# A change to a kernel

A Trainium2 kernel in raw Bass. Each change is traced through the code before it is run; then its result is given, and at the end why.

## The inputs

From the reference program:

~~~python
kernel_name = 'mk_gnn_resnorm_d4_gnn_r32_1004f0'
~~~

The reference program's inputs, by name, type and shape:

~~~text
x: float32 [10000, 512]
src: int32 [5000]
dst: int32 [5000]
edge_weight: float32 [5000]
L0_gnn_W_self: float32 [512, 512]
L0_gnn_b_self: float32 [512]
L0_gnn_W_neigh: float32 [512, 512]
L0_gnn_b_neigh: float32 [512]
L0_gnn_ln_gamma: float32 [512]
L0_gnn_ln_beta: float32 [512]
L1_gnn_self_w: float32 [512, 512]
L1_gnn_self_b: float32 [512]
L1_gnn_neigh_w: float32 [512, 512]
L1_gnn_neigh_b: float32 [512]
L2_gnn_weight: float32 [512, 512]
L3_gnn_W: float32 [512, 1536]
~~~

## The kernel

This version passes the check below. Parts that the changes do not touch are left out, as marked.

~~~python
from contextlib import ExitStack
import concourse.bass as bass
from concourse import mybir
F32 = mybir.dt.float32
F32R = mybir.dt.float32r
BF16 = mybir.dt.bfloat16
I32 = mybir.dt.int32
ALU = mybir.AluOpType
ACT = mybir.ActivationFunctionType
AX_X = mybir.AxisListType.X
P = 128
UNROLL = 4
# ... lines 13 to 15 left out
        self.slot = offset % UNROLL
        self.half = offset % 2
    def times(self, size, add=0):
# ... lines 19 to 24 left out
    def has(self, back):
        return not isinstance(self.loop, int) or self.offset >= back
class Count:
    def __init__(self, sem, per=1):
        self.sem, self.per, self.base = sem, per, 0
    def upto(self, tile, back=0):
        return tile.times(self.per, self.base + self.per * (1 - back))
    def all(self, n):
        return self.base + self.per * n
    def close(self, n):
        self.base += self.per * n
class Slots:
    def __init__(self, sems):
        self.sems, self.bases = sems, [0] * UNROLL
    def sem(self, tile):
        return self.sems[tile.slot]
# ... lines 41 to 44 left out
    def close(self, n):
        self.bases = [v for _, v in self.used(n)]
def in_steps(eng, n, stages):
    deepest = max(lag for lag, _ in stages)
    first = -(-(deepest + UNROLL) // UNROLL)
    last = n // UNROLL
    def straight(steps):
        for s in steps:
            for lag, stage in stages:
                if 0 <= s - lag < n:
                    stage(Tile(0, s - lag))
    if last - first < 2:
        straight(range(n + deepest))
        return
    straight(range(first * UNROLL))
    with eng.Fori(first, last) as i:
        for j in range(UNROLL):
            for lag, stage in stages:
                stage(Tile(i, j - lag))
    straight(range(last * UNROLL, n + deepest))
def build(nc, x, src, dst, edge_weight, w_self0, b_self0, w_neigh0, b_neigh0, gamma, beta,
          w_self1, b_self1, w_neigh1, b_neigh1, w_neigh2, w_qkv, out):
    N, D = x.shape
    E = src.shape[0]
    DC = D // P
    NT = -(-N // P)
    NREST = N - (NT - 1) * P
    ET = -(-E // P)
    EP = ET * P
    ER = E // ET
    HEADS = 8
    FH = D // HEADS
    PAD_NODE = NT * P - 1
    NOWHERE = 4 * EP
    EPS = 1e-5
    BIG = 3.0e38
    assert ER * ET == E and ER <= P and PAD_NODE >= N and D == DC * P and NT <= P and NT * P < 32768
# ... lines 82 to 88 stand in the diff
        def sb(name, shape, dt, where=ctx):
            return where.enter_context(nc.sbuf_tensor(name, shape, dt))
        def pb(name, shape, dt, where):
            return where.enter_context(nc.psum_tensor(name, shape, dt))
        def sem(name):
            return ctx.enter_context(nc.semaphore(name))
# ... lines 95 to 102 left out
        node_idx = sb("node_idx", [P, NT], I32)
# ... lines 104 to 107 left out
        pool_steps = sem("pool_steps")
# ... lines 109 to 112 left out
        def weight_split_steps(where, jobs):
# ... lines 114 to 116 left out
            def load(sp):
                for k, (w, _) in enumerate(jobs):
                    sp.dma_start(stage[:, k], w.rearrange("(c p) n -> p c n", p=P)).then_inc(weight_landed, 16)
            def high(act):
                act.wait_ge(weight_landed, 16 * (base + len(jobs)))
                for k, (_, slot) in enumerate(jobs):
                    nc.scalar.activation(w_hi[slot][:], stage[:, k], ACT.Copy).then_inc(weight_hi_done, 1)
            def low(dve):
# ... lines 125 to 129 left out
        with ExitStack() as ph:
# ... lines 131 to 161 left out
            junk = sb("junk_prep", [P, 3, P], F32, ph)
# ... lines 163 to 172 left out
            p_misc = pb("p_misc", [P, 512], F32, ph)
# ... lines 174 to 198 left out
            rows_in = sem("rows_in")
# ... lines 200 to 204 left out
            def _(sp):
# ... lines 206 to 209 left out
                sp.dma_start(src_all_i[:], src.partition_broadcast(P)).then_inc(edges_in, 16)
# ... lines 211 to 225 left out
                sp.dma_start(same_run[:], same_run_row[0, :].partition_broadcast(P)).then_inc(rows_in, 16)
                sp.wait_ge(rows_in, 16)
            @block.gpsimd
            def _(pool):
                nc.gpsimd.iota(iota_i[:], [[1, P]], base=0, channel_multiplier=0).then_inc(iotas, 1)
                nc.gpsimd.iota(iota_part_i[:], [[0, 1]], base=0, channel_multiplier=1).then_inc(iotas, 1)
                def pick(t):
# ... lines 233 to 240 left out
                    pool.sem_inc(pool_steps, 1)
# ... lines 242 to 246 left out
            def _(act):
# ... lines 248 to 255 left out
            def _(dve):
# ... lines 257 to 290 left out
                def add_hist(t):
# ... lines 292 to 294 left out
                    nc.vector.tensor_tensor(hist[:, bass.ds(t.times(P, P), P)], p_hist[t.half][:],
                                            hist[:, bass.ds(t.times(P), P)], ALU.add).then_inc(hist_sum.sem, 1)
                in_steps(dve, ET, [(0, one_hot), (2, add_hist)])
                total = hist[:, ET * P:(ET + 1) * P]
                dve.wait_ge(hist_sum.sem, hist_sum.all(ET))
# ... lines 300 to 311 left out
                def make_table(t):
                    if t.has(2):
                        dve.wait_ge(looked.sem, looked.upto(t, 2))
                    nc.vector.tensor_tensor(table[:, t.half, 0:P], base[:], hist[:, bass.ds(t.times(P), P)],
                                            ALU.add).then_inc(table_done.sem, 1)
                def rank(t):
# ... lines 318 to 321 left out
                    nc.vector.scalar_tensor_tensor(junk[:, 0, :], same.rearrange("p q o -> p (q o)"), rec[:, column, 0],
                                                   earlier[:], ALU.is_equal, ALU.mult, accum_out=rank_b[:, column])
                    at = bass.ds(t.times(P), P)
                    dve.wait_ge(looked.sem, looked.upto(t))
                    nc.vector.scalar_tensor_tensor(junk[:, 1, :], p_look[t.half][:, 0:P], 1.0, hot_lo[:, at],
                                                   ALU.mult, ALU.mult, accum_out=rank_a[:, column])
                    nc.vector.scalar_tensor_tensor(junk[:, 2, :], p_look[t.half][:, P:2 * P], 1.0, hot_lo[:, at],
                                                   ALU.mult, ALU.mult, accum_out=rec[:, column, 3])\
                        .then_inc(ranked.sem, 1)
                in_steps(dve, ET, [(0, make_table), (2, rank)])
                dve.wait_ge(ranked.sem, ranked.all(ET))
# ... lines 333 to 339 stand in the diff
                    .then_inc(rows_ready, 1)
                nc.vector.tensor_copy(src_t[:], back[:, 1:P + 1, 0]).then_inc(rows_ready, 1)
                for f in range(3):
                    last = nc.vector.tensor_copy(col_t[:, f, :], back[:, 1:P + 1, f + 1])
                last.then_inc(rows_ready, 1)
                dve.wait_ge(cols_mm, 1)
                nc.vector.tensor_copy(src_at[:], p_misc[:, 256:256 + ET])
                nc.vector.tensor_scalar(src_idx[:], p_misc[:, 256:256 + ET], float(N - 1), None, ALU.min)
                nc.vector.tensor_copy(dst_idx[:], p_misc[:, 256 + ET:256 + 2 * ET])
                nc.vector.tensor_copy(weight_at[:], p_misc[:, 256 + 2 * ET:256 + 3 * ET])
                link(nc.vector.tensor_scalar(invdeg_at[:], p_misc[:, 256 + 3 * ET:256 + 4 * ET], 1.0, None, ALU.max))
                nc.vector.reciprocal(invdeg_at[:], invdeg_at[:]).then_inc(cols_ready, 1)
            @block.tensor
            def _(pe):
# ... lines 354 to 380 left out
                nc.tensor.transpose(p_misc[:, 128:256], last_pos[:], ident[:]).then_inc(nodes_mm, 1)
# ... lines 382 to 386 left out
        gathered = slots("gathered")
        gathered2 = slots("gathered2")
        index_picked = Count(sem("index_picked"))
        scaled = Count(sem("scaled"))
        turned = Count(sem("turned"))
        summed = Count(sem("summed"))
        high_done = Count(sem("high_done"))
        low_done = Count(sem("low_done"))
        product_done = Count(sem("product_done"))
        rows_done = Count(sem("rows_done"))
# ... lines 397 to 402 stand in the diff
        y_done = Count(sem("y_done"))
        x_plus_beta = Count(sem("x_plus_beta"))
        scaled_gamma = Count(sem("scaled_gamma"))
        y2_done = Count(sem("y2_done"))
        class Norm:
            def __init__(self, name):
                self.mean = Count(sem(f"{name}_mean"))
                self.squares = Count(sem(f"{name}_squares"))
                self.std = Count(sem(f"{name}_std"))
                self.rstd = Count(sem(f"{name}_rstd"))
                self.scale = Count(sem(f"{name}_scale"))
                self.applied = Count(sem(f"{name}_applied"))
            def close(self, n):
                for count in (self.mean, self.squares, self.std, self.rstd, self.scale, self.applied):
                    count.close(n)
        norm_inner = Norm("inner")
        norm_outer = Norm("outer")
        SUM, NEG_MEAN, SQUARES, STD, RSTD, SHIFT = range(6)
        def norm_steps(norm, y, y_ready, stats, junk, target, target_free):
            def mean(dve, t):
                dve.wait_ge(y_ready.sem, y_ready.upto(t))
                nc.vector.tensor_scalar(stats[:, t.slot, NEG_MEAN:NEG_MEAN + 1], stats[:, t.slot, SUM:SUM + 1],
                                        -1.0 / D, None, ALU.mult).then_inc(norm.mean.sem, 1)
            def squares(act, t):
                act.wait_ge(norm.mean.sem, norm.mean.upto(t))
                nc.scalar.activation(junk[:, t.half, :], y[:, t.slot, :], ACT.Square,
                                     bias=stats[:, t.slot, NEG_MEAN:NEG_MEAN + 1],
                                     accum_out=stats[:, t.slot, SQUARES:SQUARES + 1]).then_inc(norm.squares.sem, 1)
            def std(act, t):
# ... lines 432 to 441 stand in the diff
            def apply(act, t):
                act.wait_ge(norm.scale.sem, norm.scale.upto(t))
                target_free(act, t)
# ... lines 445 to 451 stand in the diff
            pool.wait_ge(index_picked.sem, index_picked.upto(t))
            pool.sem_inc(pool_steps, 1)
        def split_product(bank, hi, lo, slot, w_cols=slice(None)):
            for c in range(DC):
                for a, w in ((hi, w_hi), (hi, w_lo), (lo, w_hi)):
                    last = nc.tensor.matmul(bank, a[:, c, :], w[slot][:, c, w_cols],
# ... lines 458 to 460 left out
        def edge_phase(layer, x_dram, slot, biases, jobs):
            by_weight, by_degree = layer == 2, layer == 0
            with ExitStack() as ph:
                e = sb(f"e{layer}", [P, UNROLL, D], F32, ph)
                cur = sb(f"cur_e{layer}", [P, UNROLL], I32, ph)
                hi = sb(f"edge_hi{layer}", [P, 2, DC, P], F32R, ph)
                lo = sb(f"edge_lo{layer}", [P, 2, DC, P], F32R, ph)
                rows = sb(f"rows{layer}", [P, UNROLL, D], F32, ph)
                bias_in = sb(f"bias_in_e{layer}", [P, 2, D], F32, ph)
                bias = sb(f"bias_e{layer}", [P, D], F32, ph)
                turned_bank = [pb(f"pt_e{layer}{k}", [P, DC, P], F32, ph) for k in range(2)]
                sums = sb(f"sums{layer}", [P, 2, DC, P], F32, ph)
                product_bank = [pb(f"pp_e{layer}{k}", [P, D], F32, ph) for k in range(2)]
                w_load, w_high, w_low = weight_split_steps(ph, jobs)
                block = ph.enter_context(nc.Block())
                @block.sync
                def _(sp):
# ... lines 478 to 483 stand in the diff
                            .then_inc(rows_stored.sem(t), 16)
# ... lines 485 to 490 stand in the diff
                        if t.has(UNROLL):
                            pool.wait_ge(turned.sem, turned.upto(t, UNROLL))
                        pick_index(pool, cur, dst_idx, t)
                        nc.gpsimd.indirect_dma_start(
                            e[:, t.slot, :], None, x_dram,
                            bass.IndirectOffsetOnAxis(ap=cur[:, t.slot:t.slot + 1], axis=0))\
                            .then_inc(gathered.sem(t), 16)
                    in_steps(pool, ET, [(0, gather)])
                @block.scalar
                def _(act):
                    w_high(act)
                    def weigh(t):
                        act.wait_ge(gathered.sem(t), gathered.landed(t))
                        nc.scalar.activation(e[:, t.slot, :], e[:, t.slot, :], ACT.Copy,
                                             scale=weight_at[:, bass.ds(t.times(1), 1)]).then_inc(scaled.sem, 1)
                    def high(t):
                        act.wait_ge(summed.sem, summed.upto(t))
                        if t.has(2):
                            act.wait_ge(product_done.sem, product_done.upto(t, 2))
                        nc.scalar.activation(hi[:, t.half], sums[:, t.half], ACT.Copy).then_inc(high_done.sem, 1)
                    def rows_out_plain(t):
                        act.wait_ge(product_done.sem, product_done.upto(t))
# ... lines 513 to 521 left out
                def _(dve):
                    if biases:
                        dve.wait_ge(consts_in.sem, consts_in.all(len(biases)))
                        nc.vector.tensor_tensor(bias[:], bias_in[:, 0, :], bias_in[:, 1, :], ALU.add)\
                            .then_inc(consts_made.sem, 1)
                    w_low(dve)
                    def run_sums(t):
                        dve.wait_ge(turned.sem, turned.upto(t))
                        if t.has(2):
                            dve.wait_ge(high_done.sem, high_done.upto(t, 2))
                            dve.wait_ge(low_done.sem, low_done.upto(t, 2))
# ... lines 533 to 540 left out
                    def low(t):
                        dve.wait_ge(high_done.sem, high_done.upto(t))
                        if t.has(2):
                            dve.wait_ge(product_done.sem, product_done.upto(t, 2))
                        nc.vector.tensor_tensor(lo[:, t.half], sums[:, t.half], hi[:, t.half].bitcast(F32),
                                                ALU.subtract).then_inc(low_done.sem, 1)
                    def rows_out_bias(t):
                        dve.wait_ge(product_done.sem, product_done.upto(t))
                        if t.has(UNROLL):
                            dve.wait_ge(rows_stored.sem(t), rows_stored.landed(t, 1))
                        if not t.has(1):
                            dve.wait_ge(consts_made.sem, consts_made.all(1))
                        factor = invdeg_at[:, bass.ds(t.times(1), 1)] if by_degree else 1.0
                        nc.vector.scalar_tensor_tensor(rows[:, t.slot, :], product_bank[t.half][:], factor, bias[:],
                                                       ALU.mult, ALU.add).then_inc(rows_done.sem, 1)
                    in_steps(dve, ET, [(0, run_sums), (1, low)] + ([] if by_weight else [(3, rows_out_bias)]))
                @block.tensor
                def _(pe):
                    def turn(t):
                        if by_weight:
                            pe.wait_ge(scaled.sem, scaled.upto(t))
                        else:
                            pe.wait_ge(gathered.sem(t), gathered.landed(t))
# ... lines 564 to 568 left out
                        last.then_inc(turned.sem, 1)
                    def product(t):
                        pe.wait_ge(low_done.sem, low_done.upto(t))
                        if t.has(2):
                            pe.wait_ge(rows_done.sem, rows_done.upto(t, 2))
                        split_product(product_bank[t.half][:], hi[:, t.half], lo[:, t.half], slot)\
                            .then_inc(product_done.sem, 1)
                    in_steps(pe, ET, [(0, turn), (2, product)])
            for count in (index_picked, turned, summed, high_done, low_done, product_done, rows_done):
                count.close(ET)
            for ring in (gathered, rows_stored):
                ring.close(ET)
            if by_weight:
                scaled.close(ET)
# ... lines 583 to 589 stand in the diff
                g = sb(f"g{layer}", [P, UNROLL, D], F32, ph)
                cur = sb(f"cur_n{layer}", [P, UNROLL], I32, ph)
                hi = sb(f"x_hi{layer}", [P, 2, DC, P], F32R, ph)
                lo = sb(f"x_lo{layer}", [P, 2, DC, P], F32R, ph)
                y = sb(f"y{layer}", [P, UNROLL, D], F32, ph)
# ... lines 595 to 632 stand in the diff
                            if inner:
                                sp.wait_ge(x_plus_beta.sem, x_plus_beta.upto(t, UNROLL))
                        n = NREST if isinstance(t.loop, int) and t.offset == NT - 1 else P
                        sp.dma_start(xs[0:n, t.slot, :], x_dram[bass.ds(t.times(P), n), :])\
# ... lines 637 to 649 stand in the diff
                def _(pool):
# ... lines 651 to 671 stand in the diff
                def _(act):
                    w_high(act)
                    def high(t):
                        act.wait_ge(turned.sem, turned.upto(t))
                        if t.has(2):
# ... lines 677 to 696 stand in the diff
                        if t.has(2):
# ... lines 698 to 728 stand in the diff
                    def turn(t):
                        pe.wait_ge(x_landed.sem(t), x_landed.landed(t))
                        if t.has(2):
                            pe.wait_ge(low_done.sem, low_done.upto(t, 2))
                        for c in range(DC):
                            last = nc.tensor.transpose(turned_bank[t.half][:, c, :], xs[:, t.slot, c * P:(c + 1) * P],
                                                       ident[:])
                        last.then_inc(turned.sem, 1)
                    def product(t):
                        pe.wait_ge(low_done.sem, low_done.upto(t))
                        if t.has(2):
                            pe.wait_ge(y_done.sem, y_done.upto(t, 2))
# ... lines 741 to 755 stand in the diff
            with ExitStack() as ph:
                xs = sb(f"x{layer}", [P, UNROLL, D], F32, ph)
                g = sb(f"g{layer}", [P, UNROLL, D], F32, ph)
                cur = sb(f"cur_n{layer}", [P, UNROLL], I32, ph)
                y = sb(f"y{layer}", [P, UNROLL, D], F32, ph)
                done = sb(f"done{layer}", [P, UNROLL, D], F32, ph)
                junk = sb(f"junk_n{layer}", [P, 2, D], F32, ph)
                stats = sb(f"stats{layer}", [P, UNROLL, 6], F32, ph)
                w_load, w_high, w_low = weight_split_steps(ph, jobs) if jobs else (None, None, None)
# ... lines 765 to 771 stand in the diff
                def _(sp):
                    def load(t):
                        n = NREST if isinstance(t.loop, int) and t.offset == NT - 1 else P
                        if t.has(UNROLL):
                            sp.wait_ge(y_done.sem, y_done.upto(t, UNROLL))
                        sp.dma_start(xs[0:n, t.slot, :], x_dram[bass.ds(t.times(P), n), :])\
                            .then_inc(x_landed.sem(t), 16)
                    def store(t):
                        n = NREST if isinstance(t.loop, int) and t.offset == NT - 1 else P
                        sp.wait_ge(norm_outer.applied.sem, norm_outer.applied.upto(t))
# ... lines 782 to 789 left out
                def _(pool):
                    def fetch(t):
                        if t.has(UNROLL):
                            pool.wait_ge(y_done.sem, y_done.upto(t, UNROLL))
                            pool.sem_inc(pool_steps, 1)
                        nc.gpsimd.memset(g[:, t.slot, :], 0.0).then_inc(filled.sem, 1)
                        pool.wait_ge(filled.sem, filled.upto(t))
                        pick_index(pool, cur, node_idx, t)
                        nc.gpsimd.indirect_dma_start(
                            g[:, t.slot, :], None, neigh_rows,
                            bass.IndirectOffsetOnAxis(ap=cur[:, t.slot:t.slot + 1], axis=0),
                            bounds_check=EP - 1, oob_is_err=False).then_inc(gathered.sem(t), 16)
                    in_steps(pool, NT, [(0, fetch)])
                @block.scalar
                def _(act):
                    if jobs:
                        w_high(act)
                    in_steps(act, NT, [(1, lambda t: squares(act, t)), (1, lambda t: std(act, t)),
                                       (3, lambda t: apply(act, t))])
                @block.vector
                def _(dve):
                    def residual(t):
                        dve.wait_ge(x_landed.sem(t), x_landed.landed(t))
                        dve.wait_ge(gathered.sem(t), gathered.landed(t))
                        if t.has(UNROLL):
                            dve.wait_ge(norm_outer.applied.sem, norm_outer.applied.upto(t, UNROLL))
                        nc.vector.scalar_tensor_tensor(
                            y[:, t.slot, :], xs[:, t.slot, :], 1.0, g[:, t.slot, :], ALU.mult, ALU.add,
# ... lines 818 to 824 stand in the diff
                ring.close(NT)
            norm_outer.close(NT)
        def attention(x_dram):
            with ExitStack() as keep:
                v_all = sb("v_all", [P, ET * D], F32, keep)
                scores = sb("scores", [P, ET * HEADS], F32, keep)
                exps = sb("exps", [P, ET * HEADS], F32, keep)
                query_product(x_dram, v_all, scores)
                softmax_terms(scores, exps)
                weighted_sums(v_all, exps)
        def query_product(x_dram, v_all, scores):
            with ExitStack() as ph:
                e = [sb(f"e_{side}", [P, UNROLL, D], F32, ph) for side in ("src", "dst")]
                cur = [sb(f"cur_{side}", [P, UNROLL], I32, ph) for side in ("src", "dst")]
# ... lines 839 to 854 left out
                def _(pool):
                    def gather(t):
                        if t.has(UNROLL):
                            pool.wait_ge(turned.sem, turned.upto(t, UNROLL))
                        for side in range(2):
                            nc.gpsimd.tensor_copy(cur[side][:, t.slot:t.slot + 1],
                                                  indices[side][:, bass.ds(t.times(1), 1)]).then_inc(picked.sem, 1)
                        pool.wait_ge(picked.sem, picked.upto(t))
                        pool.sem_inc(pool_steps, 1)
# ... lines 864 to 870 left out
                def _(act):
                    def high(t):
                        act.wait_ge(turned.sem, turned.upto(t))
                        if t.has(2):
                            act.wait_ge(product_done.sem, product_done.upto(t, 2))
                        for side in range(2):
                            last = nc.scalar.activation(hi[side][:, t.half], turned_bank[side][:], ACT.Copy)
                        last.then_inc(high_done.sem, 1)
                    def copy_q(t):
# ... lines 880 to 882 left out
                        nc.scalar.activation(q[:, t.half, :], banks["q"][t.half][:], ACT.Copy,
                                             scale=float(FH) ** -0.5).then_inc(q_copied.sem, 1)
                    def copy_v(t):
                        act.wait_ge(product_done.sem, product_done.upto(t))
# ... lines 887 to 890 left out
                def _(dve):
                    def low(t):
                        dve.wait_ge(high_done.sem, high_done.upto(t))
                        if t.has(2):
                            dve.wait_ge(product_done.sem, product_done.upto(t, 2))
# ... lines 896 to 898 left out
                        last.then_inc(low_done.sem, 1)
                    def score(t):
                        dve.wait_ge(product_done.sem, product_done.upto(t))
# ... lines 902 to 907 left out
                        nc.vector.tensor_reduce(scores[:, bass.ds(t.times(HEADS), HEADS)],
                                                qk[:, t.half, :].rearrange("p (h f) -> p h f", h=HEADS),
                                                AX_X, ALU.add).then_inc(scored.sem, 1)
                    in_steps(dve, ET, [(0, low), (2, score)])
                @block.tensor
                def _(pe):
                    def turn(t):
                        for side in range(2):
                            pe.wait_ge(landed[side].sem(t), landed[side].landed(t))
                        if t.has(1):
                            pe.wait_ge(low_done.sem, low_done.upto(t, 1))
# ... lines 919 to 922 left out
                        last.then_inc(turned.sem, 1)
                    def product(t):
                        pe.wait_ge(low_done.sem, low_done.upto(t))
# ... lines 926 to 932 left out
                        split_product(banks["v"][t.half][:], hi[1][:, t.half], lo[1][:, t.half], V_SLOT)\
                            .then_inc(product_done.sem, 1)
# ... lines 935 to 939 left out
        def softmax_terms(scores, exps):
            with ExitStack() as ph:
# ... lines 942 to 958 left out
                def _(pe):
# ... lines 960 to 973 left out
                def _(act):
# ... lines 975 to 981 left out
                def _(dve):
# ... lines 983 to 990 left out
                    nc.vector.tensor_tensor_scan(most[:, ::-1], penalty[:, EP:0:-1], most[:, ::-1], 0.0,
                                                 ALU.add, ALU.max).then_inc(most_steps, 1)
# ... lines 993 to 996 left out
        def weighted_sums(v_all, exps):
            with ExitStack() as ph:
# ... lines 999 to 1018 left out
                def _(sp):
                    sp.dma_start(sorted_src[:], sorted_src_row[0, :].partition_broadcast(P)).then_inc(src_row_in, 16)
                    def store(t):
# ... lines 1022 to 1028 left out
                def _(dve):
                    nc.vector.tensor_copy(only_last[:], ident[:, P - 1:P])
                    dve.wait_ge(src_row_in, 16)
                    def match(t):
# ... lines 1033 to 1038 left out
                        nc.vector.tensor_scalar(carry[:, t.half, :], mine, sorted_src[:, bass.ds(t.times(P), 1)],
                                                ident[:, P - 1:P], ALU.is_equal, ALU.mult).then_inc(matched.sem, 1)
                    def weigh(t):
                        terms = exps[:, bass.ds(t.times(HEADS), HEADS)].unsqueeze(2).to_broadcast([P, HEADS, FH])
                        nc.vector.tensor_tensor(ev[:, t.half, :].rearrange("p (h f) -> p h f", h=HEADS),
                                                v_all[:, bass.ds(t.times(D), D)].rearrange("p (h f) -> p h f", h=HEADS),
                                                terms, ALU.mult).then_inc(weighed.sem, 1)
                    def divide(t):
# ... lines 1047 to 1052 left out
                        nc.vector.reciprocal(den[:, t.half, :], den[:, t.half, :]).then_inc(den_done.sem, 1)
# ... lines 1054 to 1062 left out
                def _(pe):
# ... lines 1064 to 1075 left out
                    def carried(t):
                        if not t.has(1):
                            pe.sem_inc(totals_done.sem, 1)
# ... lines 1079 to 1086 left out
                def _(act):
# ... lines 1088 to 1090 left out
                        if t.has(2):
                            act.wait_ge(den_kept.sem, den_kept.upto(t, 2))
                        nc.scalar.activation(sums[:, t.half, 0:D], sum_bank[t.half][:], ACT.Copy)\
                            .then_inc(totals_copied.sem, 1)
                        nc.scalar.activation(sums[:, t.half, D:D + HEADS], den_bank[t.half][:], ACT.Copy)\
                            .then_inc(totals_copied.sem, 1)
                    in_steps(act, ET, [(0, copy_sums)])
# ... lines 1098 to 1107 stand in the diff
        residual_phase(3, values[2], out, [])
_INS = ["x", "src", "dst", "edge_weight", "L0_gnn_W_self", "L0_gnn_b_self", "L0_gnn_W_neigh", "L0_gnn_b_neigh",
        "L0_gnn_ln_gamma", "L0_gnn_ln_beta", "L1_gnn_self_w", "L1_gnn_self_b", "L1_gnn_neigh_w", "L1_gnn_neigh_b",
        "L2_gnn_weight", "L3_gnn_W"]
_TURNED = {"L0_gnn_W_self", "L0_gnn_W_neigh", "L1_gnn_self_w", "L1_gnn_neigh_w", "L2_gnn_weight"}
def kernel(**inputs):
# ... lines 1114 to 1128 left out
~~~

## The check

Each version is built for the chip and then run in the instruction-level simulator with its race detector on. The run must end, and the outputs must be finite and agree with the reference within bounds. A version can fail by a data race, a semaphore race, a deadlock, NaN or inf, wrong values, a read of memory that it has not written, or a refusal by the build. The simulator fills memory that was never written with NaN and refuses most reads of bytes that still belong to an earlier tile.

## Change 1, to the kernel above

~~~diff
--- before.py
+++ after.py
@@ -82,7 +82,7 @@
     records = nc.dram_tensor("records", [EP + 1, 4], F32, kind="Internal").ap()
     same_run_row = nc.dram_tensor("same_run_row", [1, EP], BF16, kind="Internal").ap()
     sorted_src_row = nc.dram_tensor("sorted_src_row", [1, EP + 1], F32, kind="Internal").ap()
-    neigh_rows = nc.dram_tensor("neigh_rows", [EP, D], F32, kind="Internal").ap()
+    neigh_rows = nc.dram_tensor("neigh_rows", [EP + 1, D], F32, kind="Internal").ap()
     values = [nc.dram_tensor(f"values{i}", [N, D], F32, kind="Internal").ap() for i in range(3)]
     ctx = ExitStack()
     with ctx:
@@ -333,7 +333,7 @@
                 nc.vector.scalar_tensor_tensor(rank_i[:], rank_a[:], 1.0, rank_b[:], ALU.add, ALU.add)\
                     .then_inc(ranks_ready, 1)
                 dve.wait_ge(nodes_mm, 1)
-                nc.vector.tensor_copy(node_idx[:], p_misc[:, 128:128 + NT])
+                nc.vector.tensor_scalar(node_idx[:], p_misc[:, 128:128 + NT], float(EP), None, ALU.min)
                 w_low(dve)
                 dve.wait_ge(back_in, 16 * (ET // 8))
                 nc.vector.tensor_tensor(same_t[:], back[:, 1:P + 1, 0], back[:, 0:P, 0], ALU.is_equal)\
@@ -397,6 +397,7 @@
         rows_stored = slots("rows_stored")
         consts_in = Count(sem("consts_in"), 16)
         consts_made = Count(sem("consts_made"))
+        fill_stored = Count(sem("fill_stored"), 16)
         x_landed = slots("x_landed")
         filled = Count(sem("filled"))
         preact_done = Count(sem("preact_done"))
@@ -432,10 +433,11 @@
                 act.wait_ge(norm.squares.sem, norm.squares.upto(t))
                 nc.scalar.activation(stats[:, t.slot, STD:STD + 1], stats[:, t.slot, SQUARES:SQUARES + 1], ACT.Sqrt,
                                      bias=eps[:, 0:1], scale=1.0 / D).then_inc(norm.std.sem, 1)
-            def scale(dve, t):
+            def rstd(dve, t):
                 dve.wait_ge(norm.std.sem, norm.std.upto(t))
                 nc.vector.reciprocal(stats[:, t.slot, RSTD:RSTD + 1], stats[:, t.slot, STD:STD + 1])\
                     .then_inc(norm.rstd.sem, 1)
+            def shift(dve, t):
                 dve.wait_ge(norm.rstd.sem, norm.rstd.upto(t))
                 nc.vector.tensor_tensor(stats[:, t.slot, SHIFT:SHIFT + 1], stats[:, t.slot, NEG_MEAN:NEG_MEAN + 1],
                                         stats[:, t.slot, RSTD:RSTD + 1], ALU.mult).then_inc(norm.scale.sem, 1)
@@ -445,7 +447,7 @@
                 nc.scalar.activation(target(t), y[:, t.slot, :], ACT.Identity,
                                      bias=stats[:, t.slot, SHIFT:SHIFT + 1],
                                      scale=stats[:, t.slot, RSTD:RSTD + 1]).then_inc(norm.applied.sem, 1)
-            return mean, squares, std, scale, apply
+            return mean, squares, std, rstd, shift, apply
         def pick_index(pool, cur, indices, t):
             nc.gpsimd.tensor_copy(cur[:, t.slot:t.slot + 1], indices[:, bass.ds(t.times(1), 1)])\
                 .then_inc(index_picked.sem, 1)
@@ -478,6 +480,10 @@
                     for k, b in enumerate(biases):
                         sp.dma_start(bias_in[:, k, :], b.partition_broadcast(P)).then_inc(consts_in.sem, 16)
                     w_load(sp)
+                    if biases:
+                        sp.wait_ge(consts_made.sem, consts_made.all(1))
+                        fill = bias_in[0:1, 0, :] if by_degree else bias[0:1, :]
+                        sp.dma_start(neigh_rows[EP:EP + 1, :], fill).then_inc(fill_stored.sem, 16)
                     def store(t):
                         sp.wait_ge(rows_done.sem, rows_done.upto(t))
                         sp.dma_start(neigh_rows[bass.ds(t.times(P), P), :], rows[:, t.slot, :])\
@@ -485,6 +491,8 @@
                     in_steps(sp, ET, [(0, store)])
                     for s, v in rows_stored.used(ET):
                         sp.wait_ge(s, v)
+                    if biases:
+                        sp.wait_ge(fill_stored.sem, fill_stored.all(1))
                 @block.gpsimd
                 def _(pool):
                     def gather(t):
@@ -583,7 +591,8 @@
             if biases:
                 consts_in.close(len(biases))
                 consts_made.close(1)
-        def node_phase(layer, x_dram, y_dram, slot, biases, jobs):
+                fill_stored.close(1)
+        def node_phase(layer, x_dram, y_dram, slot, jobs):
             inner = layer == 0
             with ExitStack() as ph:
                 xs = sb(f"x{layer}", [P, UNROLL, D], F32, ph)
@@ -595,38 +604,31 @@
                 done = sb(f"done{layer}", [P, UNROLL, D], F32, ph)
                 junk = sb(f"junk_n{layer}", [P, 2, D], F32, ph)
                 stats = sb(f"stats{layer}", [P, UNROLL, 6], F32, ph)
-                bias_in = sb(f"bias_in_n{layer}", [P, 4, D], F32, ph)
-                bias = sb(f"bias_n{layer}", [P, D], F32, ph)
+                gamma_beta = sb(f"gamma_beta{layer}", [P, 2, D], F32, ph)
                 turned_bank = [pb(f"pt_n{layer}{k}", [P, DC, P], F32, ph) for k in range(2)]
                 product_bank = [pb(f"pp_n{layer}{k}", [P, D], F32, ph) for k in range(2)]
                 if inner:
                     xb = sb("xb", [P, UNROLL, D], F32, ph)
                     y2 = sb("y_outer", [P, UNROLL, D], F32, ph)
                     stats2 = sb("stats_outer", [P, UNROLL, 6], F32, ph)
-                    z_bank = [pb(f"pz{k}", [P, D], F32, ph) for k in range(2)]
+                    centered = sb("centered", [P, 2, D], F32, ph)
                 w_load, w_high, w_low = weight_split_steps(ph, jobs)
-                rows_in = [*biases, gamma, beta] if inner else list(biases)
+                rows_in = [gamma, beta] if inner else []
                 def done_free(act, t):
                     if t.has(UNROLL):
                         act.wait_ge(rows_stored.sem(t), rows_stored.landed(t, 1))
-                def z_free(act, t):
-                    if t.has(2):
-                        act.wait_ge(y2_done.sem, y2_done.upto(t, 2))
                 if inner:
-                    mean, squares, std, scale, apply = norm_steps(
-                        norm_inner, y, y_done, stats, junk, lambda t: z_bank[t.half][:], z_free)
-                    mean2, squares2, std2, scale2, apply2 = norm_steps(
+                    mean, squares, std, rstd, _, _ = norm_steps(norm_inner, y, y_done, stats, junk, None, None)
+                    mean2, squares2, std2, rstd2, shift2, apply2 = norm_steps(
                         norm_outer, y2, y2_done, stats2, junk, lambda t: done[:, t.slot, :], done_free)
-                    used_y, final = norm_inner, norm_outer
                 else:
-                    mean, squares, std, scale, apply = norm_steps(
+                    mean, squares, std, rstd, shift, apply = norm_steps(
                         norm_outer, y, y_done, stats, junk, lambda t: done[:, t.slot, :], done_free)
-                    used_y = final = norm_outer
                 block = ph.enter_context(nc.Block())
                 @block.sync
                 def _(sp):
                     for k, b in enumerate(rows_in):
-                        sp.dma_start(bias_in[:, k, :], b.partition_broadcast(P)).then_inc(consts_in.sem, 16)
+                        sp.dma_start(gamma_beta[:, k, :], b.partition_broadcast(P)).then_inc(consts_in.sem, 16)
                     def load(t):
                         if t.has(UNROLL):
                             sp.wait_ge(y_done.sem, y_done.upto(t, UNROLL))
@@ -637,13 +639,13 @@
                             .then_inc(x_landed.sem(t), 16)
                     def store(t):
                         n = NREST if isinstance(t.loop, int) and t.offset == NT - 1 else P
-                        sp.wait_ge(final.applied.sem, final.applied.upto(t))
+                        sp.wait_ge(norm_outer.applied.sem, norm_outer.applied.upto(t))
                         sp.dma_start(y_dram[bass.ds(t.times(P), n), :], done[0:n, t.slot, :])\
                             .then_inc(rows_stored.sem(t), 16)
                     def weights(t):
                         if isinstance(t.loop, int) and t.offset == 0:
                             w_load(sp)
-                    in_steps(sp, NT, [(0, load), (3, weights), (11 if inner else 7, store)])
+                    in_steps(sp, NT, [(0, load), (3, weights), (10 if inner else 7, store)])
                     for s, v in rows_stored.used(NT):
                         sp.wait_ge(s, v)
                 @block.gpsimd
@@ -651,21 +653,16 @@
                     def fetch(t):
                         if t.has(UNROLL):
                             pool.wait_ge(preact_done.sem, preact_done.upto(t, UNROLL))
-                            pool.sem_inc(pool_steps, 1)
-                        else:
-                            pool.wait_ge(consts_made.sem, consts_made.all(1))
-                        nc.gpsimd.tensor_copy(g[:, t.slot, :], bias[:]).then_inc(filled.sem, 1)
-                        pool.wait_ge(filled.sem, filled.upto(t))
                         pick_index(pool, cur, node_idx, t)
                         nc.gpsimd.indirect_dma_start(
                             g[:, t.slot, :], None, neigh_rows,
-                            bass.IndirectOffsetOnAxis(ap=cur[:, t.slot:t.slot + 1], axis=0),
-                            bounds_check=EP - 1, oob_is_err=False).then_inc(gathered.sem(t), 16)
+                            bass.IndirectOffsetOnAxis(ap=cur[:, t.slot:t.slot + 1], axis=0))\
+                            .then_inc(gathered.sem(t), 16)
                     def add_beta(t):
                         pool.wait_ge(x_landed.sem(t), x_landed.landed(t))
                         if t.has(UNROLL):
                             pool.wait_ge(y2_done.sem, y2_done.upto(t, UNROLL))
-                        nc.gpsimd.tensor_tensor(xb[:, t.slot, :], xs[:, t.slot, :], bias_in[:, 2, :], ALU.add)\
+                        nc.gpsimd.tensor_tensor(xb[:, t.slot, :], xs[:, t.slot, :], gamma_beta[:, 1, :], ALU.add)\
                             .then_inc(x_plus_beta.sem, 1)
                     in_steps(pool, NT, [(0, fetch)] + ([(2, add_beta)] if inner else []))
                 @block.scalar
@@ -677,20 +674,17 @@
                             act.wait_ge(product_done.sem, product_done.upto(t, 2))
                         nc.scalar.activation(hi[:, t.half], turned_bank[t.half][:], ACT.Copy)\
                             .then_inc(high_done.sem, 1)
-                    stages = [(0, high), (3, lambda t: squares(act, t)), (3, lambda t: std(act, t)),
-                              (5, lambda t: apply(act, t))]
+                    stages = [(0, high), (3, lambda t: squares(act, t)), (3, lambda t: std(act, t))]
                     if inner:
-                        stages += [(7, lambda t: squares2(act, t)), (7, lambda t: std2(act, t)),
-                                   (9, lambda t: apply2(act, t))]
+                        stages += [(6, lambda t: squares2(act, t)), (6, lambda t: std2(act, t)),
+                                   (8, lambda t: apply2(act, t))]
+                    else:
+                        stages += [(5, lambda t: apply(act, t))]
                     in_steps(act, NT, stages)
                 @block.vector
                 def _(dve):
-                    dve.wait_ge(consts_in.sem, consts_in.all(len(rows_in)))
-                    if len(biases) == 2:
-                        nc.vector.tensor_tensor(bias[:], bias_in[:, 0, :], bias_in[:, 1, :], ALU.add)\
-                            .then_inc(consts_made.sem, 1)
-                    else:
-                        nc.vector.tensor_copy(bias[:], bias_in[:, 0, :]).then_inc(consts_made.sem, 1)
+                    if inner:
+                        dve.wait_ge(consts_in.sem, consts_in.all(len(rows_in)))
                     w_low(dve)
                     def low(t):
                         dve.wait_ge(high_done.sem, high_done.upto(t))
@@ -698,31 +692,46 @@
                             dve.wait_ge(product_done.sem, product_done.upto(t, 2))
                         nc.vector.tensor_tensor(lo[:, t.half], turned_bank[t.half][:], hi[:, t.half].bitcast(F32),
                                                 ALU.subtract).then_inc(low_done.sem, 1)
-                    def residual(t):
+                    def preact(t):
                         dve.wait_ge(product_done.sem, product_done.upto(t))
                         dve.wait_ge(gathered.sem(t), gathered.landed(t))
                         nc.vector.tensor_tensor(product_bank[t.half][:], product_bank[t.half][:], g[:, t.slot, :],
                                                 ALU.add).then_inc(preact_done.sem, 1)
+                    def residual(t):
                         dve.wait_ge(preact_done.sem, preact_done.upto(t))
                         if t.has(UNROLL):
-                            dve.wait_ge(used_y.applied.sem, used_y.applied.upto(t, UNROLL))
+                            if inner:
+                                dve.wait_ge(norm_inner.squares.sem, norm_inner.squares.upto(t, UNROLL))
+                                dve.wait_ge(scaled_gamma.sem, scaled_gamma.upto(t, UNROLL))
+                            else:
+                                dve.wait_ge(norm_outer.applied.sem, norm_outer.applied.upto(t, UNROLL))
                         nc.vector.scalar_tensor_tensor(
                             y[:, t.slot, :], product_bank[t.half][:], 0.0, xs[:, t.slot, :], ALU.max, ALU.add,
                             accum_out=stats[:, t.slot, SUM:SUM + 1]).then_inc(y_done.sem, 1)
+                    def center(t):
+                        dve.wait_ge(norm_inner.mean.sem, norm_inner.mean.upto(t))
+                        if t.has(2):
+                            dve.wait_ge(y2_done.sem, y2_done.upto(t, 2))
+                        nc.vector.scalar_tensor_tensor(centered[:, t.half, :], y[:, t.slot, :],
+                                                       stats[:, t.slot, NEG_MEAN:NEG_MEAN + 1], gamma_beta[:, 0, :],
+                                                       ALU.add, ALU.mult).then_inc(scaled_gamma.sem, 1)
                     def outer(t):
-                        dve.wait_ge(norm_inner.applied.sem, norm_inner.applied.upto(t))
-                        nc.vector.tensor_tensor(z_bank[t.half][:], z_bank[t.half][:], bias_in[:, 1, :], ALU.mult)\
-                            .then_inc(scaled_gamma.sem, 1)
+                        dve.wait_ge(norm_inner.rstd.sem, norm_inner.rstd.upto(t))
                         dve.wait_ge(scaled_gamma.sem, scaled_gamma.upto(t))
                         dve.wait_ge(x_plus_beta.sem, x_plus_beta.upto(t))
                         if t.has(UNROLL):
                             dve.wait_ge(norm_outer.applied.sem, norm_outer.applied.upto(t, UNROLL))
                         nc.vector.scalar_tensor_tensor(
-                            y2[:, t.slot, :], z_bank[t.half][:], 1.0, xb[:, t.slot, :], ALU.mult, ALU.add,
+                            y2[:, t.slot, :], centered[:, t.half, :], stats[:, t.slot, RSTD:RSTD + 1],
+                            xb[:, t.slot, :], ALU.mult, ALU.add,
                             accum_out=stats2[:, t.slot, SUM:SUM + 1]).then_inc(y2_done.sem, 1)
-                    stages = [(0, low), (2, residual), (2, lambda t: mean(dve, t)), (4, lambda t: scale(dve, t))]
                     if inner:
-                        stages += [(6, outer), (6, lambda t: mean2(dve, t)), (8, lambda t: scale2(dve, t))]
+                        stages = [(7, lambda t: rstd2(dve, t)), (2, preact), (7, lambda t: shift2(dve, t)),
+                                  (5, lambda t: rstd(dve, t)), (2, residual), (5, outer), (3, center), (0, low),
+                                  (2, lambda t: mean(dve, t)), (5, lambda t: mean2(dve, t))]
+                    else:
+                        stages = [(2, preact), (4, lambda t: rstd(dve, t)), (2, residual), (0, low),
+                                  (4, lambda t: shift(dve, t)), (2, lambda t: mean(dve, t))]
                     in_steps(dve, NT, stages)
                 @block.tensor
                 def _(pe):
@@ -741,15 +750,15 @@
                         split_product(product_bank[t.half][:], hi[:, t.half], lo[:, t.half], slot)\
                             .then_inc(product_done.sem, 1)
                     in_steps(pe, NT, [(0, turn), (1, product)])
-            for count in (index_picked, filled, turned, high_done, low_done, product_done, preact_done, y_done):
+            for count in (index_picked, turned, high_done, low_done, product_done, preact_done, y_done):
                 count.close(NT)
             for ring in (gathered, rows_stored, x_landed):
                 ring.close(NT)
             consts_in.close(len(rows_in))
-            consts_made.close(1)
             norm_outer.close(NT)
             if inner:
-                norm_inner.close(NT)
+                for count in (norm_inner.mean, norm_inner.squares, norm_inner.std, norm_inner.rstd):
+                    count.close(NT)
                 for count in (x_plus_beta, scaled_gamma, y2_done):
                     count.close(NT)
         def residual_phase(layer, x_dram, y_dram, jobs):
@@ -765,7 +774,7 @@
                 def done_free(act, t):
                     if t.has(UNROLL):
                         act.wait_ge(rows_stored.sem(t), rows_stored.landed(t, 1))
-                mean, squares, std, scale, apply = norm_steps(
+                mean, squares, std, rstd, shift, apply = norm_steps(
                     norm_outer, y, y_done, stats, junk, lambda t: done[:, t.slot, :], done_free)
                 block = ph.enter_context(nc.Block())
                 @block.sync
@@ -818,7 +827,8 @@
                             accum_out=stats[:, t.slot, SUM:SUM + 1]).then_inc(y_done.sem, 1)
                     if jobs:
                         w_low(dve)
-                    in_steps(dve, NT, [(0, residual), (0, lambda t: mean(dve, t)), (2, lambda t: scale(dve, t))])
+                    in_steps(dve, NT, [(2, lambda t: rstd(dve, t)), (0, residual), (2, lambda t: shift(dve, t)),
+                                       (0, lambda t: mean(dve, t))])
             for count in (index_picked, filled, y_done):
                 count.close(NT)
             for ring in (gathered, rows_stored, x_landed):
@@ -1098,10 +1108,10 @@
             rows_done.close(ET)
             rows_stored.close(ET)
         edge_phase(0, x, 0, (b_self0, b_neigh0), [(w_neigh1, 2)])
-        node_phase(0, x, values[0], 1, (b_self0,), [(w_self1, 0)])
+        node_phase(0, x, values[0], 1, [(w_self1, 0)])
         edge_phase(1, values[0], 2, (b_self1, b_neigh1), [(w_neigh2, 1)])
         Q_SLOT, K_SLOT, V_SLOT = 2, 0, 1
-        node_phase(1, values[0], values[1], 0, (b_self1, b_neigh1), [(w_qkv[:, 0:D], Q_SLOT)])
+        node_phase(1, values[0], values[1], 0, [(w_qkv[:, 0:D], Q_SLOT)])
         edge_phase(2, values[1], 1, (), [(w_qkv[:, D:2 * D], K_SLOT)])
         residual_phase(2, values[1], values[2], [(w_qkv[:, 2 * D:3 * D], V_SLOT)])
         attention(values[2])
~~~

### Trace

1. The diff, hunk by hunk.
 - `neigh_rows` grows from EP to EP + 1 rows in DRAM.
 - `node_idx` becomes min(p_misc, EP) instead of a plain copy.
 - New semaphore count `fill_stored`, per 16.
 - `scale` splits into `rstd` and `shift`; `norm_steps` returns six functions.
 - `edge_phase` sync: after `consts_made`, stores a fill row to `neigh_rows[EP]`, and waits for it at the end.
 - `node_phase`: loses `biases`, `bias_in`, `bias` and `z_bank`; gains `gamma_beta` and `centered` [P, 2, D].
 - Node sync: constants load into `gamma_beta`; store lag falls from 11 to 10.
 - Node Pool: prefill, `filled` and one `sem_inc(pool_steps)` go; the gather loses its bounds check.
 - Node Scalar: the inner `apply` goes, lags change.
 - Node Vector: `residual` splits into `preact` and `residual`; `center` is new; `outer` reads `centered`; stage order is rearranged.
 - Closes are adapted; `residual_phase` takes the six names and a new Vector order; two calls drop biases.

2. Fill row values. In layer 0, `rows_out_bias` computes product * invdeg + bias with bias = b_self0 + b_neigh0. A node without edges formerly had g prefilled with `bias_in[:, 0, :]`, which was b_self0. The fill takes `bias_in[0:1, 0, :]`, again b_self0. In layer 1 the old prefill was b_self1 + b_neigh1, and the fill takes `bias[0:1, :]`, the same sum. Both agree.

3. Ordering of the fill. `sp.wait_ge(consts_made.sem, consts_made.all(1))` precedes the DMA. `consts_made` is incremented by the Vector add that waits for both `consts_in`, so `bias_in` has landed and `bias` is written. `w_load(sp)` comes first and depends on nothing later in this queue. Counts: in layer 0 `all(1)` is 1; `consts_made.close(1)` runs once per edge phase with biases, and the node close is removed along with the node increment. In layer 1 it is 2. `fill_stored.all(1)` is 16, then 32. The final wait puts the row in DRAM before the block ends. The Vector engine also waits `consts_made.all(1)`; two waiters on one value do no harm.

4. Indices for empty nodes. The old index lay beyond EP - 1 for empty nodes (`NOWHERE = 4 * EP`) and was skipped by the bounds check. Now it clamps to EP, a valid row. `tensor_scalar` into I32 from PSUM with an fp32 scalar and ALU.min has the form of `src_idx`. Padding nodes may index the last pad row; whatever valid index they hold is at most EP.
 Does `residual_phase(2)` still work? It keeps `bounds_check=EP - 1, oob_is_err=False` and a memset of 0. Index EP exceeds EP - 1, so it is skipped and zero stays. The bound is inclusive, as its earlier pairing with EP rows shows. Layer 3 takes the same path. The fill row holds stale layer 1 biases there, but is never fetched.
 Can a real index be negative or exceed EP? Positions come from the prep code, which the old bounds check already passed; the lines that make `last_pos` are left out. Negative values would have been out of bounds before, and nothing printed produces them.

5. Pool WAR on g. `fetch` waits `preact_done.upto(t, UNROLL)`: the Vector add that reads g[slot] four tiles earlier is finished. The gather then overwrites g. `cur[slot]` is rewritten by `pick_index`; the indirect DMA of t-4 must have read it. `gathered.landed(t-4)` was waited by Vector before that preact, so this follows. The dropped `sem_inc(pool_steps, 1)` is separate from the one `pick_index` retains. Does anything wait on `pool_steps`? No printed line does; the `residual_phase` and `edge_phase` variants issue different numbers of increments per tile, so no fixed total is visible.

6. Uninitialised rows. `g` now receives all 128 rows. The rest tile: xs rows beyond NREST in the last tile hold the earlier tile's data in that slot, as before. If NT is 8, slot 3 held tile 3. Unchanged by the diff.

7. Vector order for the inner case in one step s: rstd2(s-7), preact(s-2), shift2(s-7), rstd(s-5), residual(s-2), outer(s-5), center(s-3), low(s), mean(s-2), mean2(s-5).
 Scalar at step s: high(s), squares(s-3), std(s-3), squares2(s-6), std2(s-6), apply2(s-8).
 Deadlock trial. rstd(s-5) needs std(s-5), Scalar step s-2. That needs high(s-2), which needs turned(s-2) and product_done(s-4). squares(s-5) needs mean(s-5), Vector step s-3. rstd2(s-7) needs std2(s-7), Scalar step s-1, and mean2(s-7), Vector step s-2. Scalar step s-1 includes high(s-1), which needs turned(s-1) and product(s-3); turned(s-1) needs low(s-3), Vector step s-3. product(s-3) needs low(s-3) and y_done(s-5). All are earlier.
 preact(s-2) needs product(s-2), PE step s-1; PE queue order there is turn(s-1), product(s-2). product(s-2) needs low(s-2), Vector step s-2, and y_done(s-4), Vector step s-2. turn(s-1) needs x_landed and low(s-3). These close.
 low(s) needs high(s), Scalar step s, whose predecessor apply2(s-9) needs shift2(s-9), Vector step s-2. It also waits product_done(s-2), already met by preact.

8. Slot reuse on Vector. residual(s-2) needs squares(s-6), Scalar step s-3, and scaled_gamma(s-6), center at Vector step s-3. outer(s-5) needs applied2(s-9), Scalar step s-1; Scalar step s-1 is free of Vector step s as shown. center(s-3) needs mean(s-3), Vector step s-1, and y2_done(s-5), outer just issued in this step. That is why outer precedes center; no cycle. Without it `centered[half]` would be unsafe.

9. `stats` columns. residual(t) rewrites SUM of the slot; mean(t-4) read it, and Scalar squares(t-4), waited here, itself waited for that mean. mean(t) rewrites NEG_MEAN[slot]; readers are squares(t-4) and center(t-4), both waited by residual(t). SQUARES[slot] rewritten by squares(t) on Scalar, with std(t-4) its earlier reader on Scalar: does an explicit chain exist? outer(t-4) waits rstd(t-4), which waits std(t-4).

 Does squares(t) follow that chain? Its wait is mean(t), Vector step t+2. rstd(t-4) is Vector step t+1, earlier on the same queue and waiting for std(t-4), so the chain exists. STD[slot] rewritten by std(t): its reader rstd(t-4) is Vector step t+1, and outer(t-4), also step t+1, waits `norm_inner.rstd`; center at step t+1 and mean(t) follow it in order. RSTD[slot] rewritten by rstd(t) at step t+5: reader outer(t-4) at step t+1, whose y2_done is waited by center(t-2), step t+1. Closed.

10. `stats2`: outer(t) waits applied2(t-4), which follows shift2 and rstd2. SHIFT is covered too. `shift2` waits `norm.rstd`, issued two positions earlier, so the Vector read of RSTD has its semaphore. `junk[half]` is shared by squares and squares2 on Scalar, as before: now squares(s-3) and squares2(s-6) use opposite halves in one step. squares2(s-6) uses the half of s; squares of step s+1 is tile s-2, the same half. Both are write-only dumps on one engine; squares(s-2) waits mean(s-2), Vector step s. Vector step s holds shift2(s-7), which proves std2(s-7) only. So squares2(s-6) and squares(s-2) are separated on Scalar by std2(s-6), which waits `norm.squares` of squares2(s-6). That wait on the same queue closes the pair. Likewise std(s-3) closes squares(s-3) against squares2(s-5).

11. xb: add_beta(t) waits y2_done(t-4). xs: load waits y_done and x_plus_beta. turn read xs earlier, before y_done. Pool: fetch(s) needs preact(s-4), Vector step s-2, whose outer(s-7) needs add_beta(s-7), Pool step s-5. Closed.
 product(t) overwrites the bank after y_done(t-2). preact to residual of one tile has the `preact_done` wait, with shift2 and rstd between.

12. Operands. `outer` uses three SBUF inputs, scalar [P, 1] fp32, start partition 0 throughout: legal. `center` likewise. Values: (y - mean) * gamma * rstd + x + beta equals the old inner norm. Is gamma/beta indexing right? Row 0 is gamma, row 1 beta, matching `[gamma, beta]`. The `consts_in` wait on Vector covers gamma. Pool's add_beta reads `gamma_beta[:, 1, :]`: formerly fetch waited `consts_made`, which implied `consts_in`; that wait is removed. What orders it now? add_beta(0) waits only x_landed(0), another DMA's semaphore. fetch(0), (1), (2) precede it with index_picked only. At UNROLL, fetch(4) waits preact_done(0), but add_beta(0) is issued at step 2 and add_beta(1) at step 3, both before fetch(4).

13. The page on DMA in the Trainium skill says DMAs from one queue are not ordered in completion, and that only the full semaphore increment tells that data has landed. The beta broadcast DMA is issued on sync before load(0), but x_landed(0) reaching 16 does not prove beta landed. So add_beta(0) reads `gamma_beta[:, 1, :]` with no wait tied to its writer. Nothing else on Pool waits `consts_in`.

14. `residual_phase` order: rstd(s-2), residual(s), shift(s-2), mean(s) on Vector; squares, std at lag 1 and apply at lag 3 on Scalar. residual(s) needs apply(s-4), Scalar step s-1, which needs shift(s-4), step s-2. No cycle. The non-inner node order: rstd(s-4) needs std at Scalar step s-1; closed similarly.

15. Forecast. The fill row, clamps, stage order and slot reuse close. The unguarded access is Pool's first `add_beta` reading beta against the DMA that writes it. The two lack ordering on every schedule, so a race detector should report it, ahead of any NaN that unlanded bytes could give.

Verdict before the run: it fails with a data race (chance of passing: 8 in 100).

### Result

The version passed the check.

## Why change 1 passed

A near version deadlocked:

~~~text
DeadlockException: Deadlock detected!
simulate(): machine quiescent with 12 timeline(s) still parked — deadlock:
  Core 0: DVE waits for an instruction of its own.
  The program has branches, so an instruction said to be still to come may never run.
  Core 0: DVE is stuck at I-2377 (TensorScalarPtr, kernel.py:713): y2_done (Sem167) is 0 and must be >= 1. DVE I-2383 (TensorScalarPtr, kernel.py:725) would add 1, but comes 3 instructions after this wait, on the same engine; 18 more instructions would add to it.
[cut]
~~~

From that version to this one (the hunks that bear on the fault; 7 others are left out):

~~~diff
--- before.py
+++ after.py
@@ -727,10 +726,11 @@
                             xb[:, t.slot, :], ALU.mult, ALU.add,
                             accum_out=stats2[:, t.slot, SUM:SUM + 1]).then_inc(y2_done.sem, 1)
-                    stages = [(0, low), (2, residual), (2, lambda t: mean(dve, t))]
                     if inner:
-                        stages += [(3, center), (5, outer), (5, lambda t: mean2(dve, t)),
-                                   (7, lambda t: scale2(dve, t))]
+                        stages = [(7, lambda t: rstd2(dve, t)), (2, preact), (7, lambda t: shift2(dve, t)),
+                                  (5, lambda t: rstd(dve, t)), (2, residual), (5, outer), (3, center), (0, low),
+                                  (2, lambda t: mean(dve, t)), (5, lambda t: mean2(dve, t))]
                     else:
-                        stages += [(4, lambda t: scale(dve, t))]
+                        stages = [(2, preact), (4, lambda t: rstd(dve, t)), (2, residual), (0, low),
+                                  (4, lambda t: shift(dve, t)), (2, lambda t: mean(dve, t))]
                     in_steps(dve, NT, stages)
                 @block.tensor
~~~

The rule is in the code: an engine runs its own queue in order, so a wait whose only increment comes later on that queue never ends. `center(t)` waits `y2_done.upto(t, 2)`, and `outer` on the same Vector queue makes that increment.

In step 5, `center(2)` needs `outer(0)`. The near version lists `(3, center), (5, outer)`, so the wait comes first. Its message fits: `y2_done` "is 0 and must be >= 1", and the increment "comes 3 instructions after this wait, on the same engine". This version lists `(5, outer), (3, center)`, so `outer(s-5)` precedes `center(s-3)` in every step.

The riskier-looking read, beta in `add_beta`, is ordered by the DMA page of the Trainium skill. Each semaphore increment is a strongly ordered write that lands after every earlier write of its SDMA engine. Sync issues the beta broadcast before `load(0)`, a 128-partition load that the page puts on all 16 engines. Thus 16 on `x_landed` covers beta as well. That the race detector applies this same rule is likely; no message names the pair.

On a chip. No chip run of this version is shown, and a pass in the simulator leaves that open.

The trace in hindsight. Step 13 went wrong: "x_landed(0) reaching 16 does not prove beta landed". It took the page's general statement that completion is not FIFO and did not count engines. The page's counterexample is a later DMA on one engine after an earlier one on 16. Here the later DMA is `xs[0:n, t.slot, :]` with n = 128 for tile 0, so k = 16 and every engine posts its own ordered increment behind its beta writes. The order of `for k, b in enumerate(rows_in)` before `in_steps(sp, ...)` shows this.

Step 15's "lack ordering on every schedule" falls with it.

Step 12 rightly saw that the removed `consts_made` wait had covered beta for Pool. Step 8 rightly closed the real hazard, that `outer` must precede `center`, and the near version's deadlock bears it out.

To carry over. When a direct wait on a DMA is removed, check whether a later DMA from the same issuing engine, waited in full and spread over all 16 SDMA engines, still covers it. When stages of one engine wait on each other, check their order within a single step.
